# A change to a kernel

A Trainium2 kernel in raw Bass. Each change is traced through the code before it is run; then its result is given, and at the end why.

## The inputs

From the reference program:

~~~python
kernel_name = 'mk_decoder_postln_d4_seqx_r8_f91a09'
~~~

The reference program's inputs, by name, type and shape:

~~~text
x: float32 [16, 128, 256]
ctx_2048: float32 [16, 128, 256]
mask_BxS2_bk0: bool [16, 128]
L0_attn_Wq: float32 [256, 256]
L0_attn_Wk: float32 [256, 256]
L0_attn_Wv: float32 [256, 256]
L0_attn_Wo: float32 [256, 256]
L0_ffn_router_w: float32 [256, 16]
L0_ffn_router_b: float32 [16]
L0_ffn_expert_w: float32 [256, 256]
L0_ffn_expert_b: float32 [256]
L1_attn_w_qkvz: float32 [6144, 256]
L1_attn_w_ba: float32 [32, 256]
L1_attn_conv_w: float32 [4096, 4]
L1_attn_dt_bias: float32 [16]
L1_attn_A_log: float32 [16]
L1_attn_norm_weight: float32 [128]
L1_attn_w_out: float32 [256, 2048]
L1_xattn_time_decay: float32 [256]
L1_xattn_time_first: float32 [256]
L1_ffn_gate_w: float32 [16, 256]
L1_ffn_w_gate: float32 [16, 256, 176]
L1_ffn_w_up: float32 [16, 256, 176]
L1_ffn_w_down: float32 [16, 176, 256]
L1_ffn_sw_gate: float32 [256, 352]
L1_ffn_sw_up: float32 [256, 352]
L1_ffn_sw_down: float32 [352, 256]
L2_attn_wq: float32 [2048, 256]
L2_attn_wk: float32 [512, 256]
L2_attn_wv: float32 [512, 256]
L2_attn_wo: float32 [256, 2048]
L2_xattn_W_qkv: float32 [768, 256]
L2_xattn_W_o: float32 [256, 256]
L2_xattn_beta_q: float32 []
L2_xattn_beta_k: float32 []
L2_xattn_gate: float32 []
L2_xattn_log_tau: float32 []
L2_ffn_w_gate_up: float32 [1408, 256]
L2_ffn_w_down: float32 [256, 704]
L3_attn_w_qkv: float32 [256, 768]
L3_attn_b_qkv: float32 [768]
L3_attn_w_out: float32 [256, 256]
L3_attn_b_out: float32 [256]
L3_xattn_Wh: float32 [2, 128, 128]
L3_xattn_wg_w: float32 [256, 256]
L3_xattn_wo_w: float32 [256, 256]
L3_xattn_gn_gamma: float32 [256]
L3_xattn_gn_beta: float32 [256]
L3_ffn_w1: float32 [1024, 256]
L3_ffn_w2: float32 [256, 1024]
~~~

## The kernel

This version passes the check below. Parts that the changes do not touch are left out, as marked.

~~~python
from contextlib import ExitStack
import math
import numpy as np
import concourse.bass as bass
from concourse import mybir
F32 = mybir.dt.float32
BF16 = mybir.dt.bfloat16
U32 = mybir.dt.uint32
I32 = mybir.dt.int32
U8 = mybir.dt.uint8
ALU = mybir.AluOpType
ACT = mybir.ActivationFunctionType
AX = mybir.AxisListType
B, S, D = 16, 128, 256
DC = D // 128
TOK = B * S
GROUP = 4
NEG = -1.0e30
class Shared:
    def __init__(self, nc, ctx, dram):
        self.nc, self.dram = nc, dram
        self.turn_next = True
        def sb(name, shape, dt=F32):
            return ctx.enter_context(nc.sbuf_tensor(name, shape, dt))
        self.x = sb("x_tok", [128, B, D])
        self.xT = sb("x_chan", [128, DC, TOK])
        self.mem = sb("ctx_tok", [128, B, D])
        self.memT = sb("ctx_chan", [128, DC, TOK])
        self.ident = sb("ident", [128, 128])
        self.identb = sb("identb", [128, 128], BF16)
        self.ones = sb("ones", [128, 128])
        self.ahead = {}
        self.stats = sb("ln_stats_buf", [128, B, 6])
        self.moments = sb("ln_moments_buf", [128, B, 2])
# ... lines 35 to 40 stand in the diff
        flat = t[:, at:at + math.prod(shape)]
        if len(shape) == 1:
            return flat
        if len(shape) == 2:
            return flat.rearrange("p (a b) -> p a b", a=shape[0])
        return flat.rearrange("p (a b c) -> p a b c", a=shape[0], b=shape[1])
    if sublayer is layer1_wkv:
        first = ctx.enter_context(g.nc.sbuf_tensor("weights_ahead", [128, 2048], F32))
        g.ahead.update({
            "l1f_gw": part(first, 0, DC, 32), "l1f_consts": part(first, 64, 538), "l1f_swgu": part(first, 602, DC, 2, SHARED),
            "l2x_wq": part(first, 0, DC, D), "l2x_knobs": part(first, 512, 4)})
# ... lines 52 to 57 left out
class Layer:
# ... lines 59 to 68 left out
    def sb(self, name, shape, dt=F32):
        return self.ctx.enter_context(self.nc.sbuf_tensor(f"{self.name}_{name}", shape, dt))
# ... lines 71 to 73 left out
    def sem_set(self, names):
        return {n: self.sem(n) for n in names.split()}
# ... lines 76 to 80 left out
def pe_turn_x(pe, g, ready, turned, turned_out, first=0, stop=None, elsewhere=0):
    nc = g.nc
    for n in range(first, stop or TURNS) if g.turn_next else ():
        c, t0 = n % DC, n // DC * GROUP
# ... lines 85 to 91 left out
def act_turn_x(act, g, turned, turned_out, first=0, stop=None):
    nc = g.nc
    for n in range(first, stop or TURNS) if g.turn_next else ():
        c, t0 = n % DC, n // DC * GROUP
# ... lines 96 to 122 left out
    V = g.nc.vector
# ... lines 124 to 145 left out
HEADS, HD = 16, 16
PAIR = 2
def per_tile(L, name, shape, dt=F32):
# ... lines 149 to 153 left out
def narrow_attention(nc, g, name, rotary):
    HALF_HEADS = HEADS // 2
    RING = 4
    EARLY = 12
    with Layer(nc, name) as L:
# ... lines 159 to 169 left out
        qT = L.sb("qT", [128, 2, 4, 128])
        kT = L.sb("kT", [128, 2, 4, 128])
        vals = L.sb("vals", [128, RING, HEADS, 32])
# ... lines 173 to 175 left out
        oT = L.sb("oT", [128, DC, 128])
# ... lines 177 to 180 left out
        s = L.sem_set("loaded w_loaded wo_loaded xT0_loaded xT1_loaded xT2_loaded xT3_loaded x_loaded ctx_loaded zeroed ones_made mask_made biased qk_proj v_proj qk_out v_out rope_products roped packed qT_out kT_out "
                      "scores filled maxed shifted exped probs_turned probs_out pv wide_out back inverted normed "
                      "o_turned o_out out added ln_stats ln_mean ln_var ln_sqrt ln_inverted ln_out x_turned x_turned_out")
        ps = g.ps
# ... lines 185 to 191 left out
        def _(sp):
            d = g.dram
            def load_channels(n):
                sp.dma_start(g.xT[:, :, n * 512:(n + 1) * 512], d["xT"][n].rearrange("p (c t) -> p c t", c=DC)).then_inc(s[f"xT{n}_loaded"], 16)
            if rotary:
                load_channels(0)
            sp.dma_start(w[:].rearrange("p c n -> p (c n)"), d[f"{name}_w"]).then_inc(s["w_loaded"], 16)
            if rotary:
                sp.dma_start(g.ident[:], d["ident"]).then_inc(s["loaded"], 16)
                sp.dma_start(ropes[:], d["ropes"]).then_inc(s["loaded"], 16)
            else:
                sp.dma_start(bias[:], d["l3a_bias"].broadcast_to([128, 4 * D])).then_inc(s["loaded"], 16)
                sp.dma_start(fill[:], d["causal_fill"]).then_inc(s["loaded"], 16)
            sp.dma_start(maskf[:], d["causal"]).then_inc(s["loaded"], 16)
# ... lines 206 to 209 left out
            if rotary:
                sp.dma_start(g.x[:].rearrange("p b d -> p (b d)"), d["x"]).then_inc(s["x_loaded"], 16)
                sp.dma_start(g.mem[:].rearrange("p b d -> p (b d)"), d["ctx"]).then_inc(s["ctx_loaded"], 16)
                sp.dma_start(g.memT[:].rearrange("p c t -> p (c t)"), d["ctxT"]).then_inc(s["ctx_loaded"], 16)
                sp.wait_ge(s["ctx_loaded"], 32)
        @block.gpsimd
        def _(pool):
            nc.gpsimd.memset(rot[:], 0.0).then_inc(s["zeroed"], 1)
            nc.gpsimd.memset(vals[:], 1.0).then_inc(s["ones_made"], 1)
            if rotary:
                nc.gpsimd.memset(g.ones[:], 1.0).then_inc(s["ones_made"], 1)
            else:
                pool.wait_ge(s["loaded"], 48)
                nc.gpsimd.tensor_tensor(g.x[:], g.x[:], bc(bias[:, 3 * D:], 1, B), ALU.add).then_inc(s["biased"], 1)
        @block.scalar
        def _(act):
# ... lines 226 to 233 left out
            def values_moved(i):
# ... lines 235 to 237 left out
                A(vals[:, i % RING, :, 0:HD], ps[:, 5, 0:D].rearrange("p (h e) -> p h e", h=HEADS), ACT.Copy).then_inc(s["v_out"], 1)
            def packed(i):
                act.wait_ge(s["packed"], i + 1)
                A(qT[:, i % 2], ps[:, 4, :].rearrange("p (q n) -> p q n", n=128), ACT.Copy).then_inc(s["qT_out"], 1)
                A(kT[:, i % 2], ps[:, 5, :].rearrange("p (q n) -> p q n", n=128), ACT.Copy).then_inc(s["kT_out"], 1)
            def exps(i, h):
                act.wait_ge(s["shifted"], 2 * i + h + 1)
                A(heads(probs, h), heads(shifted, h), ACT.Exp, scale=HD ** -0.5).then_inc(s["exped"], 1)
# ... lines 246 to 251 left out
            def output_moved(i):
                act.wait_ge(s["o_turned"], i + 1)
                A(oT[:], ps[:, 7, 0:D].rearrange("p (c n) -> p c n", c=DC), ACT.Copy).then_inc(s["o_out"], 1)
# ... lines 255 to 363 left out
        def _(pe):
            mm_, turn = nc.tensor.matmul, nc.tensor.transpose
# ... lines 366 to 386 left out
            def scores(i):
                pe.wait_ge(s["qT_out"], i + 1)
                pe.wait_ge(s["kT_out"], i + 1)
                if i:
                    pe.wait_ge(s["probs_out"], 2 * i)
                for n in range(4):
                    mm_(ps[:, n, :], g.identb[:], maskb[:].rearrange("p h n -> p (h n)"), start=True, stop=False)
                for q in range(4):
                    for n in range(4):
                        rows = slice(32 * n, 32 * n + 32)
                        mm = mm_(ps[:, n, q * 128:(q + 1) * 128], qT[rows, i % 2, q, :], kT[rows, i % 2, q, :], start=False, stop=q == 3)
                mm.then_inc(s["scores"], 1)
# ... lines 399 to 470 left out
def layer0_cross(nc, g):
    QUADS = B // GROUP
    EARLY = 12
    with Layer(nc, "l0x") as L:
# ... lines 475 to 484 left out
        ps = g.ps
# ... lines 486 to 500 left out
        def _(pe):
            def scores(q):
                for i in range(q * GROUP, (q + 1) * GROUP):
                    for c in range(DC):
                        mm = nc.tensor.matmul(ps[:, 2 + q, i % 4 * 128:(i % 4 + 1) * 128], g.xT[:, c, i * 128:(i + 1) * 128],
                                              g.memT[:, c, i * 128:(i + 1) * 128], start=c == 0, stop=c == 1)
                mm.then_inc(s["scores"], 1)
# ... lines 508 to 602 left out
def layer0_ffn(nc, g):
    SEGS = 8
    LONG = TOK // SEGS
    with Layer(nc, "l0f") as L:
# ... lines 607 to 626 left out
        gate = L.sb("gate", [128, LONG])
# ... lines 628 to 632 left out
        ps = g.ps
# ... lines 634 to 745 left out
            V.tensor_scalar(above[:], score[:], least[:, 0:1], None, ALU.is_gt).then_inc(s["chain"], 1)
            V.tensor_scalar(equal[:], score[:], least[:, 0:1], None, ALU.is_equal).then_inc(s["chain"], 1)
# ... lines 748 to 800 left out
KH, VH = 8, 16
# ... lines 802 to 808 left out
def layer1_delta(nc, g):
    with Layer(nc, "l1a") as L:
# ... lines 811 to 829 left out
        e, aT, att, al, vt, z, go, oT, uw = (L.sb(n, [128, VH, 128]) for n in "e aT att al vt z go oT uw".split())
# ... lines 831 to 837 left out
        blk_mem, y_mem, yT_mem = (nc.dram_tensor(f"l1a_{n}_mem", (8, VH, BLK, BLK), F32, kind="Internal").ap() for n in ("blk", "y", "yT"))
# ... lines 839 to 850 left out
        ps = g.ps
# ... lines 852 to 1191 left out
        def _(act):
# ... lines 1193 to 1221 left out
            def square(i, h):
# ... lines 1223 to 1325 left out
        def _(v):
# ... lines 1327 to 1332 left out
            def convolve(i, first, step):
                for u in range(first, first + 2):
                    if step == 0:
                        v.wait_ge(s["tap"], 4 * i + u + 1)
                    else:
                        v.wait_ge(s["conv_chain"], 8 * i + 2 * first + 2 * (step - 1) + u % 2 + 1)
# ... lines 1339 to 1347 left out
            v.wait_ge(s["loaded"], 16 * 3)
# ... lines 1349 to 1447 left out
            def gate(i, h):
# ... lines 1449 to 1451 left out
            def sum_gated(i, h):
                v.wait_ge(s["gsq"], 2 * i + h + 1)
                V.tensor_reduce(ss[:, HALF * h:HALF * h + HALF], heads(oT, h), AX.X, ALU.add).then_inc(s["gsum"], 1)
# ... lines 1455 to 1515 left out
            v.wait_ge(s["zeroed"], 3)
# ... lines 1517 to 1544 left out
            for h in range(2):
                gate(last, h)
# ... lines 1547 to 1551 left out
                V.reciprocal(now, now).then_inc(s["g_inverted"], 1)
                v.wait_ge(s["g_inverted"], h + 1)
                V.tensor_tensor(heads(go, h), heads(go, h), bc(now, 2, 128), ALU.mult).then_inc(s["normed"], 1)
            apply(0)
# ... lines 1556 to 1561 stand in the diff
        td = L.sb("td", [128, DC])
        decay, gap, fresh, keep, num, den, qv = (L.sb(n, [128, TOK]) for n in "decay gap fresh keep num den qv".split())
        old, new = (L.sb(n, [128, DC, TOK]) for n in "old new".split())
        top, aa, bb = (L.sb(n, [128, TOK + 1]) for n in "top aa bb".split())
# ... lines 1566 to 1572 stand in the diff
        START = -1.0e38
        QUADS = B // GROUP
# ... lines 1575 to 1587 stand in the diff
                sp.dma_start(g.moe_sums[n].rearrange("(t p) n -> p t n", p=128), bc(zero[:], 1, B + 1)).then_inc(s["sums_cleared"], 16)
# ... lines 1589 to 1602 stand in the diff
                else:
                    pe.wait_ge(s["y_made"], 2 + n % QUADS // 2)
                    pe.wait_ge(s["added"], n - QUADS + 1)
                for j in range(GROUP):
# ... lines 1607 to 1611 left out
            pe_turn_x(pe, g, s["ln_out"], s["x_turned"], s["x_turned_out"], first=TURNS // 2, elsewhere=EARLY)
        @block.scalar
        def _(act):
            A = nc.scalar.activation
            def slopes(c):
                act.wait_ge(s["slopes_made"], 1)
# ... lines 1618 to 1626 stand in the diff
                act.wait_ge(s["keep_arg"], c + 1)
                A(keep[:], keep[:], ACT.Exp, scale=-1.0).then_inc(s["keep_made"], 1)
                if c == 0:
                    slopes(1)
                    act.wait_ge(s["knots_made"], 1)
                A(new[:, c], gap[:], ACT.Relu, bias=less[:, c:c + 1], scale=-1.0).then_inc(s["new_arg"], 1)
                A(old[:, c], gap[:], ACT.Relu, bias=tf[:, c:c + 1]).then_inc(s["old_arg"], 1)
                act.wait_ge(s["new_arg"], c + 1)
# ... lines 1635 to 1640 stand in the diff
                    act.wait_ge(s["den_made"], 2 * c + h + 1)
                    A(piece(den, h), piece(den, h), ACT.Ln).then_inc(s["den_ln"], 1)
# ... lines 1643 to 1648 stand in the diff
            act_sqrt(act, g, s, EARLY, B, 2)
            act_turn_x(act, g, s["x_turned"], s["x_turned_out"])
        @block.vector
        def _(v):
            V = nc.vector
            count = [0]
            def link(ins):
                count[0] += 1
                ins.then_inc(s["chain"], 1)
                v.wait_ge(s["chain"], count[0])
            starts = slice(0, TOK, S)
            now = slice(1, TOK + 1)
            def find_gap(c):
                k = g.xT[:, c, :]
                v.wait_ge(s["slopes"], c + 1)
                link(V.memset(decay[:, starts], START))
                V.tensor_tensor_scan(top[:, now], decay[:], k, 0.0, ALU.add, ALU.max).then_inc(s["top_made"], 1)
                v.wait_ge(s["top_made"], c + 1)
                link(V.tensor_tensor(gap[:], k, top[:, 0:TOK], ALU.subtract))
                link(V.memset(gap[:, starts], -START))
            def weights_of_state(c):
                w = td[:, c:c + 1]
                V.tensor_scalar(fresh[:], gap[:], w, 0.0, ALU.subtract, ALU.min).then_inc(s["fresh_arg"], 1)
                V.tensor_scalar(keep[:], gap[:], w, 0.0, ALU.subtract, ALU.max).then_inc(s["keep_arg"], 1)
            def scans(c):
                v.wait_ge(s["fresh_made"], c + 1)
                V.tensor_tensor(fv[:], fresh[:], g.memT[:, c, :], ALU.mult).then_inc(s["fv_made"], 1)
                v.wait_ge(s["keep_made"], c + 1)
# ... lines 1677 to 1686 left out
            v.wait_ge(s["exped"], 1)
            V.tensor_scalar(td[:], td[:], -1.0, None, ALU.mult).then_inc(s["slopes_made"], 1)
            V.tensor_scalar(less[:], tf[:], -1.0, None, ALU.mult).then_inc(s["knots_made"], 1)
# ... lines 1690 to 1695 left out
            v.wait_ge(s["old_made"], 1)
            link(V.tensor_tensor(den[:], old[:, 0], bb[:, 0:TOK], ALU.mult))
            V.tensor_tensor(den[:], den[:], new[:, 0], ALU.add).then_inc(s["den_made"], 2)
            V.tensor_tensor(qv[:], new[:, 0], g.memT[:, 0, :], ALU.mult).then_inc(s["qv_made"], 1)
# ... lines 1700 to 1708 left out
            v.wait_ge(s["old_made"], 2)
# ... lines 1710 to 1713 left out
            V.tensor_tensor(qv[:], new[:, 1], g.memT[:, 1, :], ALU.mult).then_inc(s["qv_made"], 1)
# ... lines 1715 to 1738 left out
def layer1_moe(nc, g):
    QUADS = B // GROUP
    CHUNKS = (128, 128, SHARED - 256)
    SLOT_HI, SLOT_LO = 8, 16
    RING = 8
    EARLY = 12
    BATCH = EXPERTS // 4
    with Layer(nc, "l1f") as L:
# ... lines 1747 to 1765 left out
        before = L.sb("before", [128, EXPERTS, B + 1], BF16)
# ... lines 1767 to 1794 left out
        s = L.sem_set("next_loaded swd_loaded tabled score_padded taken_padded restart_ones restart_made oneb_made zeroed "
# ... lines 1796 to 1800 left out
        w_loaded = [L.sem(f"w{n}_loaded") for n in range(4)]
        fetched = [L.sem(f"fetched{e}") for e in range(EXPERTS)]
        y_loaded = [L.sem(f"y{q}_loaded") for q in range(QUADS)]
        ps = g.ps
        block = L.block()
        @block.sync
        def _(sp):
            d = g.dram
            sp.dma_start(rows_by_tile[:, 0:B, 0:D], g.x[:]).then_inc(s["x_put"], 16)
            sp.wait_ge(s["zeroed"], 1)
            sp.dma_start(rows_in[TOK:TOK + 128, :], zero[:]).then_inc(s["pad_put"], 16)
            for n in range(4):
# ... lines 1813 to 1815 left out
                sp.dma_start(wgu[:, e].rearrange("p e c h n -> p (e c h n)"), d["l1f_wgu"][n]).then_inc(w_loaded[n], 16)
                sp.dma_start(wd1[:, e, :].rearrange("p e n -> p (e n)"), d["l1f_wd1"][n]).then_inc(w_loaded[n], 16)
# ... lines 1818 to 1828 left out
            sp.dma_start(g.ahead["l2a_wk"][:], d["l2a_wk"].rearrange("(c p) (h n) -> p c h n", p=128, h=KV)).then_inc(s["next_loaded"], 16)
            sp.dma_start(g.ahead["l2a_wv"][:], d["l2a_wv"].rearrange("(c p) n -> p c n", p=128)).then_inc(s["next_loaded"], 16)
            sp.dma_start(g.ahead["l2a_wq"][:], d["l2a_wq"].rearrange("(c p) (h n) -> p c h n", p=128, h=16)).then_inc(s["next_loaded"], 16)
            sp.dma_start(g.memT[:].rearrange("p c t -> p (c t)"), d["ctxT"]).then_inc(s["restored"], 16)
            sp.wait_ge(s["next_loaded"], 48)
            sp.wait_ge(s["restored"], 16)
        @block.gpsimd
        def _(pool):
            P = nc.gpsimd
            P.memset(score[:, :, EXPERTS:], 2.0).then_inc(s["score_padded"], 1)
            P.memset(zero[:], 0.0).then_inc(s["zeroed"], 1)
# ... lines 1840 to 1844 left out
            def gather(e):
                P.indirect_dma_start(xe[:, e % RING, :], None, rows_in, bass.IndirectOffsetOnAxis(slot[:, e:e + 1], 0),
                                     bounds_check=TOK + 127, oob_is_err=False).then_inc(fetched[e], 16)
# ... lines 1848 to 1853 left out
            for e in range(EXPERTS):
# ... lines 1855 to 1860 left out
                P.indirect_dma_start(g.moe_sums[e % 2], bass.IndirectOffsetOnAxis(slot[:, e:e + 1], 0), ye[:, e, :], None,
                                     bounds_check=TOK + 127, oob_is_err=True, compute_op=ALU.add).then_inc(summed_up, 16)
# ... lines 1863 to 2145 left out
KV = 4
def layer2_attention(nc, g):
    with Layer(nc, "l2a") as L:
# ... lines 2149 to 2152 left out
        qT = L.sb("qT", [128, HEADS, 128])
        kT = L.sb("kT", [128, KV, 128])
        vals = L.sb("vals", [128, KV, 128])
        ready = L.sb("ready", [128, KV, 128])
        oT = L.sb("oT", [128, HEADS, 128])
# ... lines 2158 to 2166 left out
        ps = g.ps
# ... lines 2168 to 2259 left out
        def _(v):
# ... lines 2261 to 2313 left out
            def weight_rounded(m):
                wt, part, outs, n = matrices[m]
                data = staged[:, 0:chunked(wt, part) * outs].rearrange("p (c m) -> p c m", m=outs)
                into = wt.q1T if part == 1 else wt.q2T
# ... lines 2318 to 2337 left out
        def _(pe):
            mm_, turn = nc.tensor.matmul, nc.tensor.transpose
# ... lines 2340 to 2353 left out
            def scores(i, h):
                pe.wait_ge(s["k_out"], i + 1)
                pe.wait_ge(s["q_out"], i * 2 + (h + 1))
                for q in (2 * h, 2 * h + 1):
                    for k in range(4):
                        mm = mm_(ps[:, q, k * 128:(k + 1) * 128], qT[:, 4 * q + k, :], kT[:, (4 * q + k) // SHARE, :], start=True, stop=True)
                mm.then_inc(s["scores"], 1)
# ... lines 2361 to 2409 left out
def layer2_cross(nc, g):
    GROUPS = ((0, 4), (4, 8), (8, 12), (12, 14), (14, 16))
    QUADS = B // GROUP
    EARLY = 14
    with Layer(nc, "l2x") as L:
# ... lines 2415 to 2418 left out
        qT = L.sb("qT", [128, DC, TOK])
# ... lines 2420 to 2427 left out
        oT = L.sb("oT", [128, B, DC, 128])
        s = L.sem_set("wo_loaded knobs_exp queries q_out coef_made scores sc_out chain maxed exped kept inverted normed "
                      "probs_turned probs_out read o_out out moved ln_stats ln_mean ln_var ln_sqrt ln_out x_turned x_turned_out")
        ps = g.ps
# ... lines 2432 to 2437 left out
        def _(pe):
            for q in range(QUADS):
# ... lines 2440 to 2454 left out
                mm.then_inc(s["scores"], 1)
            pe.wait_ge(s["wo_loaded"], 16)
            pe.wait_ge(s["sc_out"], QUADS)
            for n, (t0, t1) in enumerate(GROUPS):
# ... lines 2459 to 2466 left out
                for k in range(t0 // 2, t1 // 2):
# ... lines 2468 to 2473 left out
                    mm.then_inc(s["read"], 1)
# ... lines 2475 to 2487 left out
        def _(act):
            A = nc.scalar.activation
            def queries_moved(q):
                for m in range(DC):
                    act.wait_ge(s["queries"], q * DC + m + 1)
                    A(qT[:, m, q * 512:(q + 1) * 512], ps[:, (q * DC + m) % 2, :], ACT.Copy).then_inc(s["q_out"], 1)
            def scores_moved(q):
                act.wait_ge(s["scores"], q + 1)
# ... lines 2496 to 2498 left out
            def exps(n):
# ... lines 2500 to 2503 left out
                ins.then_inc(s["exped"], 1)
# ... lines 2505 to 2510 left out
            def attended(n):
# ... lines 2512 to 2514 left out
                for k in range(t0 // 2, t1 // 2):
                    act.wait_ge(s["read"], k + 1)
                    A(oT[:, 2 * k:2 * k + 2, :, :].rearrange("p a c n -> p (a c n)"), ps[:, 5 + k % 2, :], ACT.Copy).then_inc(s["o_out"], 1)
# ... lines 2518 to 2540 left out
        def _(v):
            V = nc.vector
            count = [0]
            def link(ins):
                count[0] += 1
                ins.then_inc(s["chain"], 1)
                v.wait_ge(s["chain"], count[0])
# ... lines 2548 to 2554 left out
            def select(n):
# ... lines 2556 to 2569 left out
                v.wait_ge(s["exped"], n + 1)
# ... lines 2571 to 2601 left out
class Quantised:
    def __init__(self, nc, ctx, name, inner, halves):
        self.name, self.inner, self.up, self.ternary = name, inner, inner * halves, halves == 1
        self.chunks = [min(128, inner - k) for k in range(0, inner, 128)]
        def sb(part, shape, dt=F32):
            return ctx.enter_context(nc.sbuf_tensor(f"{name}_{part}", shape, dt))
# ... lines 2608 to 2611 left out
        self.spread = [nc.dram_tensor(f"{name}_spread{n}", (2, m), F32, kind="Internal").ap() for n, m in ((1, self.up), (2, D))]
# ... lines 2613 to 2616 left out
def quantised_ffn(nc, g, wt):
# ... lines 2618 to 2620 left out
    QUADS = B // GROUP
    EARLY = 12
    with Layer(nc, wt.name) as L:
# ... lines 2624 to 2637 left out
        s = L.sem_set("next_loaded const chain x_scaled xq_done xq_turned xqT_done up gu_done act_done h_product h_max h_scale h_inverse "
# ... lines 2639 to 2647 left out
        @block.sync
        def _(sp):
            if g.turn_next:
                d = g.dram
# ... lines 2652 to 2658 stand in the diff
                    sp.dma_start(g.out[t0:t1].rearrange("b s d -> s b d"), g.x[:, t0:t1, :]).then_inc(s["stored"], 16)
                sp.wait_ge(s["stored"], 64)
        @block.gpsimd
        def _(pool):
# ... lines 2663 to 2766 left out
        def _(v):
            V = nc.vector
            count = [0]
            def link(ins):
                count[0] += 1
                ins.then_inc(s["chain"], 1)
                v.wait_ge(s["chain"], count[0])
# ... lines 2774 to 2843 left out
RH = 2
def layer3_attention(nc, g):
    HALF_HEADS = HEADS // 2
    RING = 4
    QUADS = B // GROUP
    EARLY = 12
    TILES = 4
    with Layer(nc, "l3a") as L:
# ... lines 2852 to 2858 left out
        qT = [L.sb(f"qT{n}", [128, 2, GROUP * S]) for n in range(2)]
        kT = [L.sb(f"kT{n}", [128, 2, 2, GROUP * S]) for n in range(2)]
        vals = L.sb("vals", [128, RING, HEADS, 32])
# ... lines 2862 to 2864 left out
        oT = L.sb("oT", [128, DC, 128])
# ... lines 2866 to 2869 left out
        s = L.sem_set("loaded wo_loaded shifts_made ones_made mask_made biased qk_proj qk_out v_proj v_out "
                      "scores filled maxed shifted exped probs_turned probs_out pv wide_out back inverted normed "
                      "o_turned o_out out added ln_stats ln_mean ln_var ln_sqrt ln_inverted ln_out x_turned x_turned_out")
        ps = g.ps
# ... lines 2874 to 2882 left out
        def _(sp):
            d = g.dram
            sp.dma_start(bias[:], d["l3a_bias"].broadcast_to([128, 2 * D])).then_inc(s["loaded"], 16)
            sp.dma_start(fill[:], d["causal_fill"]).then_inc(s["loaded"], 16)
            sp.dma_start(maskf[:], d["causal"]).then_inc(s["loaded"], 16)
# ... lines 2888 to 2895 left out
        def _(act):
            A = nc.scalar.activation
            def qk_moved(n):
                act.wait_ge(s["qk_proj"], n + 1)
                now, m = n // TILES % 2, n % TILES // 2
                if n % 2 == 0:
                    A(qT[now][:, m, :], ps[:, qk_bank(n), :], ACT.Identity, bias=shifts[:, m:m + 1]).then_inc(s["qk_out"], 1)
# ... lines 2903 to 2907 left out
            def exps(i, h):
                act.wait_ge(s["shifted"], 2 * i + h + 1)
                A(heads(probs, h), heads(shifted, h), ACT.Exp, scale=HD ** -0.5).then_inc(s["exped"], 1)
# ... lines 2911 to 2916 left out
            def output_moved(i):
                act.wait_ge(s["o_turned"], i + 1)
                A(oT[:], ps[:, 7, 0:D].rearrange("p (c n) -> p c n", c=DC), ACT.Copy).then_inc(s["o_out"], 1)
# ... lines 2920 to 2951 left out
        def _(v):
# ... lines 2953 to 2968 left out
            def fill_future(i, h):
                v.wait_ge(s["scores"], i + 1)
# ... lines 2971 to 2991 left out
            v.wait_ge(s["loaded"], 48)
# ... lines 2993 to 2996 left out
            for i in range(B):
                if i:
                    v.wait_ge(s["exped"], 2 * i)
# ... lines 3000 to 3020 left out
        def _(pe):
            mm_, turn = nc.tensor.matmul, nc.tensor.transpose
# ... lines 3023 to 3039 left out
            def scores(i):
                if i % GROUP == 0:
                    pe.wait_ge(s["qk_out"], (i // GROUP + 1) * TILES)
                if i:
                    pe.wait_ge(s["filled"], 2 * i)
                qt, kt = qT[i // GROUP % 2], kT[i // GROUP % 2]
                now = slice(i % GROUP * 128, (i % GROUP + 1) * 128)
                for n in range(4):
                    mm_(ps[:, n, :], g.identb[:], maskb[:].rearrange("p h n -> p (h n)"), start=True, stop=False)
                for q in range(4):
                    for n in range(4):
                        rows = slice(32 * n, 32 * n + 32)
                        mm = mm_(ps[:, n, q * 128:(q + 1) * 128], qt[rows, q // 2, now], kt[rows, q // 2, q % 2, now], start=False, stop=q == 3)
                mm.then_inc(s["scores"], 1)
            def turn_probs(i, n):
                pe.wait_ge(s["exped"], 2 * i + n // 2 + 1)
# ... lines 3056 to 3092 left out
            for n in range(TILES):
                project_qk(n)
                if n == 1:
                    pe.wait_ge(s["loaded"], 48)
# ... lines 3097 to 3100 left out
            for i in range(B):
# ... lines 3102 to 3119 left out
                if i + 1 < B:
                    scores(i + 1)
# ... lines 3122 to 3129 left out
            turn_output(B - 1)
            output(B - 1)
            pe_turn_x(pe, g, s["ln_out"], s["x_turned"], s["x_turned_out"])
def layer3_retention(nc, g):
# ... lines 3134 to 3164 stand in the diff
            for n, name in enumerate(("l3x_gamma", "l3x_beta")):
                sp.dma_start(gb[:, n, :], d[name].broadcast_to([128, D])).then_inc(s["gb_loaded"], 16)
        @block.gpsimd
        def _(pool):
            P = nc.gpsimd
            pool.wait_ge(s["gb_loaded"], 32)
            for q in range(QUADS):
                quad = gates[:, q * GROUP:(q + 1) * GROUP, :]
                pool.wait_ge(s["gate_out"], 2 * q + 2)
                if q >= 2:
                    pool.wait_ge(s["centred"], q - 1)
                P.tensor_tensor(slopes[q % 2][:], quad, bc(gb[:, 0, :], 1, GROUP), ALU.mult).then_inc(s["sloped"], 1)
                pool.wait_ge(s["sloped"], q + 1)
                P.tensor_tensor(quad, quad, bc(gb[:, 1, :], 1, GROUP), ALU.mult).then_inc(s["offset"], 1)
# ... lines 3179 to 3202 stand in the diff
                    for i in (2 * n, 2 * n + 1):
                        for c in range(DC):
                            mm = mm_(ps[:, 2 + n % 2, i % 2 * D:(i % 2 + 1) * D], g.xT[:, c, i * 128:(i + 1) * 128], wg[:, c, :], start=c == 0, stop=c == 1)
                    mm.then_inc(s["gate"], 1)
            def attend(q):
                if q == 0:
                    pe.wait_ge(s["chain"], 4)
                for h in range(RH):
                    if q:
                        pe.wait_ge(s["read_out"], RH * (q - 1) + h + 1)
                    mm_(ps[:, h, :], att[:, h, :], vals[:, h, q * GROUP:(q + 1) * GROUP, :].rearrange("p b n -> p (b n)"),
                        start=True, stop=True).then_inc(s["read"], 1)
# ... lines 3215 to 3224 left out
            def output(q):
                for n in (2 * q, 2 * q + 1):
                    pe.wait_ge(s["o_turned_out"], n + 1)
                    if n >= 2:
                        pe.wait_ge(s["added"], 2 * n - 2)
                    for i in (2 * n, 2 * n + 1):
# ... lines 3231 to 3245 stand in the diff
            gate(1)
            attend(1)
            gate(2)
            attend(2)
            gate(3)
# ... lines 3251 to 3256 left out
        def _(act):
            A = nc.scalar.activation
            def gate_kept(q):
                for n in (2 * q, 2 * q + 1):
                    act.wait_ge(s["gate"], n + 1)
                    A(gates[:, 2 * n:2 * n + 2, :].rearrange("p t n -> p (t n)"), ps[:, 2 + n % 2, :], ACT.Relu).then_inc(s["gate_out"], 1)
            def attended(q):
                for h in range(RH):
                    act.wait_ge(s["read"], RH * q + h + 1)
                    A(o[:, q * GROUP:(q + 1) * GROUP, h * 128:(h + 1) * 128], ps[:, h, :].rearrange("p (b n) -> p b n", b=GROUP),
                      ACT.Copy).then_inc(s["read_out"], 1)
            def group_sqrt(q):
                act.wait_ge(s["gn_var"], q + 1)
                A(rstd[:, q * GROUP:(q + 1) * GROUP], rstd[:, q * GROUP:(q + 1) * GROUP], ACT.Sqrt).then_inc(s["gn_sqrt"], 1)
            def turned(q):
# ... lines 3272 to 3280 stand in the diff
            gate_kept(1)
            attended(1)
            group_sqrt(0)
            gate_kept(2)
# ... lines 3285 to 3300 left out
        def _(v):
            V = nc.vector
            count = [0]
            def link(ins):
                count[0] += 1
                ins.then_inc(s["chain"], 1)
                v.wait_ge(s["chain"], count[0])
            def group_stats(q):
                t0, t1 = q * GROUP, (q + 1) * GROUP
                v.wait_ge(s["read_out"], RH * (q + 1))
# ... lines 3311 to 3319 left out
            def group_gated(q):
# ... lines 3321 to 3323 left out
                v.wait_ge(s["sloped"], q + 1)
                for t in range(t0, t1):
                    ins = V.scalar_tensor_tensor(o[:, t, :], o[:, t, :], g.moments[:, t, 0:1], slopes[q % 2][:, t - t0, :], ALU.subtract, ALU.mult)
# ... lines 3327 to 3329 left out
                v.wait_ge(s["offset"], q + 1)
# ... lines 3331 to 3344 left out
            def normalise(t0, t1, part):
                v.wait_ge(s["ln_sqrt"], part)
                V.reciprocal(g.rstd[:, t0:t1], g.rstd[:, t0:t1]).then_inc(s["ln_inverted"], 1)
                v.wait_ge(s["ln_inverted"], part)
# ... lines 3349 to 3358 stand in the diff
            link(V.tensor_scalar(neg[:], att[:], -1.0, None, ALU.mult))
            link(V.tensor_tensor(att[:], att[:], neg[:], ALU.max))
            link(V.tensor_scalar(att[:], att[:], 1.0, None, ALU.max))
# ... lines 3362 to 3379 left out
def build_decoder(nc, dram, out, sublayers):
# ... lines 3381 to 3429 left out
def layouts(a):
# ... lines 3431 to 3440 left out
    wv = w[:, 2 * D:].reshape(D, HEADS, HD)[:, places].reshape(D, D)
    t["l3a_w"] = by_partition(np.concatenate([w[:, :2 * D], wv], 1))
    t["l3a_wo"] = by_partition(a["L3_attn_w_out"].reshape(HEADS, HD, D)[places].reshape(D, D))
    t["l3a_bias"] = np.concatenate([b[2 * D:].reshape(HEADS, HD)[places].reshape(-1), a["L3_attn_b_out"]]).reshape(1, -1)
    t["l3a_shifts"] = np.concatenate([b[:D].reshape(2, 128).T, b[D:2 * D].reshape(2, 128).T], 1)
    t["mask"] = a["mask_BxS2_bk0"]
    for n in ("L0_ffn_router_b", "L0_ffn_expert_b"):
        t[n] = a[n].reshape(1, -1)
    t["l0f_rw"] = np.pad(a["L0_ffn_router_w"], ((0, 0), (0, 32 - ROUTED)))
    t["L0_ffn_expert_w"] = a["L0_ffn_expert_w"]
    for n in ("L1_xattn_time_first", "L1_xattn_time_decay"):
        t[n] = a[n].reshape(DC, 128).T
    t["l2a_wq"], t["l2a_wk"], t["l2a_wv"], t["l2a_wo"] = (a[f"L2_attn_{n}"].T for n in ("wq", "wk", "wv", "wo"))
    t["l2x_wq"], t["l2x_wo"] = by_partition(a["L2_xattn_W_qkv"][:D].T), by_partition(a["L2_xattn_W_o"].T)
    t["l2x_knobs"] = np.stack([a[f"L2_xattn_{n}"] for n in ("beta_q", "beta_k", "gate", "log_tau")]).reshape(1, 4)
    for name, first, second in (("l2f", "L2_ffn_w_gate_up", "L2_ffn_w_down"), ("l3f", "L3_ffn_w1", "L3_ffn_w2")):
        down = a[second]
        t[f"{name}_w1"], t[f"{name}_w1T"] = a[first].reshape(128, -1), by_partition(a[first].T)
# ... lines 3459 to 3465 stand in the diff
    t["l1a_wp"], t["l1a_wz"] = w[..., :512].reshape(KH, 128, -1), w[..., 512:].reshape(KH, 128, -1)
    ba = a["L1_attn_w_ba"].reshape(KH, 2, 2, D)
    t["l1a_wba"] = np.concatenate([ba[:, 0].reshape(VH, D), ba[:, 1].reshape(VH, D)]).T
    cw = a["L1_attn_conv_w"].reshape(QKV, 128, CONV)
    t["l1a_conv"] = np.concatenate([np.stack([cw[KH:2 * KH], cw[:KH]], 1).reshape(-1, 128, CONV), cw[2 * KH:]]).reshape(-1, CONV)
    t["l1a_dt"], t["l1a_alog"] = a["L1_attn_dt_bias"].reshape(1, VH), a["L1_attn_A_log"].reshape(1, VH)
    t["l1a_nw"] = a["L1_attn_norm_weight"].reshape(128, 1)
    t["l1a_wo"] = a["L1_attn_w_out"].T.reshape(KH, 2, 128, D).transpose(0, 2, 1, 3).reshape(KH, 128, -1)
# ... lines 3474 to 3476 left out
    t["l1f_swd"] = swd.reshape(3, 128, D).transpose(1, 0, 2).reshape(128, -1)
    gu = np.stack([a["L1_ffn_w_gate"], a["L1_ffn_w_up"]], 2).reshape(4, EXPERTS // 4, DC, 128, 2, INNER)
    t["l1f_wgu"] = gu.transpose(0, 3, 1, 2, 4, 5).reshape(4, 128, -1)
    wd = a["L1_ffn_w_down"].reshape(4, EXPERTS // 4, INNER, D).transpose(0, 2, 1, 3)
    t["l1f_wd0"], t["l1f_wd1"] = wd[:, :128].transpose(1, 0, 2, 3).reshape(128, -1), wd[:, 128:].reshape(4, INNER - 128, -1)
    return t
def kernel(**inputs):
# ... lines 3484 to 3488 left out
    arrays, dram = {}, {}
    for name, a in {**layouts(inputs), **shape_constants()}.items():
# ... lines 3491 to 3493 left out
        dram[name] = nc.dram_tensor(f"in_{name}_dram", a.shape, dt, kind="ExternalInput").ap()
# ... lines 3495 to 3498 left out
~~~

## The check

Each version is built for the chip and then run in the instruction-level simulator with its race detector on. The run must end, and the outputs must be finite and agree with the reference within bounds. A version can fail by a data race, a semaphore race, a deadlock, NaN or inf, wrong values, a read of memory that it has not written, or a refusal by the build. The simulator fills memory that was never written with NaN and refuses most reads of bytes that still belong to an earlier tile.

## Change 1, to the kernel above

~~~diff
--- before.py
+++ after.py
@@ -35,6 +35,8 @@
         self.rstd = sb("ln_rstd_buf", [128, B])
         self.scratch = sb("ln_scratch", [128, 1])
         self.moe_sums = [nc.dram_tensor(f"moe_sums{n}", (TOK + 128, D), F32, kind="Internal").ap() for n in range(2)]
+        self.keys_ahead = nc.dram_tensor("l3x_keys_ahead", (128, RH * TOK), F32, kind="Internal").ap()
+        self.vals_ahead = nc.dram_tensor("l3x_vals_ahead", (128, RH * TOK), F32, kind="Internal").ap()
         self.ps = ctx.enter_context(nc.psum_tensor("banks", [128, 8, 512], F32))
 def hold(ctx, g, sublayer):
     def part(t, at, *shape):
@@ -1556,6 +1558,7 @@
             for h in range(2):
                 add(last, h)
             layer_norm(1, True)
+PARCELS = 4
 def layer1_wkv(nc, g):
     with Layer(nc, "l1x") as L:
         tf = L.sb("tf", [128, DC])
@@ -1566,7 +1569,11 @@
         fv = L.sb("fv", [128, TOK])
         less = L.sb("less", [128, DC])
         zero = L.sb("zero", [128, D])
-        s = L.sem_set("loaded next_loaded zeroed sums_cleared wd_loaded exped slopes_made knots_made slopes chain top_made fresh_arg keep_arg new_arg old_arg fresh_made keep_made new_made old_made "
+        wh = L.sb("wh", [128, RH, 128])
+        whT = L.sb("whT", [128, RH, 128])
+        square = L.sb("square", [128, RH, 128])
+        parcel = L.sb("parcel", [128, PARCELS, 512])
+        s = L.sem_set("wh_loaded squared square_out made parcelled sent loaded next_loaded zeroed sums_cleared wd_loaded exped slopes_made knots_made slopes chain top_made fresh_arg keep_arg new_arg old_arg fresh_made keep_made new_made old_made "
                       "fv_made a_scanned b_scanned qv_made num_made den_made den_ln den_inverted y_made y_turned added "
                       "ln_stats ln_mean ln_var ln_sqrt ln_inverted ln_lowered ln_applied ln_out x_turned x_turned_out")
         ps = g.ps
@@ -1575,13 +1582,18 @@
         EARLY = B // 2
         shift = L.sb("shift", [128, B])
         HALF_TOK = TOK // 2
+        SENT = 2 * RH * QUADS
         block = L.block()
+        def ahead_bank(n):
+            return (6, 7, 0, 1)[n % PARCELS]
         def piece(t, h):
             return t[:, h * HALF_TOK:(h + 1) * HALF_TOK]
         @block.sync
         def _(sp):
             sp.dma_start(tf[:], g.dram["L1_xattn_time_first"]).then_inc(s["loaded"], 16)
             sp.dma_start(td[:], g.dram["L1_xattn_time_decay"]).then_inc(s["loaded"], 16)
+            sp.dma_start(wh[:].rearrange("p h n -> p (h n)"), g.dram["l3x_wh"]).then_inc(s["wh_loaded"], 16)
+            sp.dma_start(whT[:].rearrange("p h n -> p (h n)"), g.dram["l3x_whT"]).then_inc(s["wh_loaded"], 16)
             sp.dma_start(g.mem[:].rearrange("p b d -> p (b d)"), g.dram["l1f_wd0"]).then_inc(s["wd_loaded"], 16)
             sp.wait_ge(s["zeroed"], 1)
             for n in range(2):
@@ -1589,14 +1601,36 @@
             sp.dma_start(g.ahead["l1f_gw"][:].rearrange("p c n -> p (c n)"), g.dram["l1f_gw"]).then_inc(s["next_loaded"], 16)
             sp.dma_start(g.ahead["l1f_consts"][:], g.dram["l1f_consts"]).then_inc(s["next_loaded"], 16)
             sp.dma_start(g.ahead["l1f_swgu"][:].rearrange("p c h n -> p (c h n)"), g.dram["l1f_swgu"]).then_inc(s["next_loaded"], 16)
+            for n in range(SENT):
+                into = (g.vals_ahead, g.keys_ahead)[n // (RH * QUADS)]
+                k = n % (RH * QUADS)
+                sp.wait_ge(s["parcelled"], n + 1)
+                sp.dma_start(into[:, k * 512:(k + 1) * 512], parcel[:, n % PARCELS, :]).then_inc(s["sent"], 16)
             sp.wait_ge(s["sums_cleared"], 32)
             sp.wait_ge(s["wd_loaded"], 16)
             sp.wait_ge(s["next_loaded"], 48)
+            sp.wait_ge(s["sent"], 16 * SENT)
         @block.gpsimd
         def _(pool):
             nc.gpsimd.memset(zero[:], 0.0).then_inc(s["zeroed"], 1)
         @block.tensor
         def _(pe):
+            pe.wait_ge(s["wh_loaded"], 32)
+            for h in range(RH):
+                mm = nc.tensor.matmul(ps[:, 2, h * 128:(h + 1) * 128], whT[:, h, :], whT[:, h, :], start=True, stop=True)
+            mm.then_inc(s["squared"], 1)
+            for n in range(SENT):
+                h, q = n // QUADS % RH, n % QUADS
+                if n >= PARCELS:
+                    pe.wait_ge(s["parcelled"], n - PARCELS + 1)
+                if n < RH * QUADS:
+                    for j in range(GROUP):
+                        t = q * GROUP + j
+                        mm = nc.tensor.matmul(ps[:, ahead_bank(n), j * 128:(j + 1) * 128], g.memT[:, h, t * 128:(t + 1) * 128], wh[:, h, :], start=True, stop=True)
+                else:
+                    pe.wait_ge(s["square_out"], 1)
+                    mm = nc.tensor.matmul(ps[:, ahead_bank(n), :], square[:, h, :], g.memT[:, h, q * 512:(q + 1) * 512], start=True, stop=True)
+                mm.then_inc(s["made"], 1)
             for n in range(DC * QUADS):
                 if n < QUADS:
                     pe.wait_ge(s["y_made"], 1)
@@ -1618,9 +1652,18 @@
                 if c:
                     act.wait_ge(s["top_made"], c)
                 A(decay[:], g.xT[:, c, :], ACT.Identity, scale=0.0, bias=td[:, c:c + 1]).then_inc(s["slopes"], 1)
+            def parcels(first, stop):
+                for n in range(first, stop):
+                    act.wait_ge(s["made"], n + 1)
+                    if n >= PARCELS:
+                        act.wait_ge(s["sent"], 16 * (n - PARCELS + 1))
+                    A(parcel[:, n % PARCELS, :], ps[:, ahead_bank(n), :], ACT.Copy).then_inc(s["parcelled"], 1)
             act.wait_ge(s["loaded"], 32)
             A(td[:], td[:], ACT.Exp).then_inc(s["exped"], 1)
             slopes(0)
+            act.wait_ge(s["squared"], 1)
+            A(square[:].rearrange("p h n -> p (h n)"), ps[:, 2, 0:RH * 128], ACT.Copy).then_inc(s["square_out"], 1)
+            parcels(0, 3)
             for c in range(DC):
                 act.wait_ge(s["fresh_arg"], c + 1)
                 A(fresh[:], fresh[:], ACT.Exp).then_inc(s["fresh_made"], 1)
@@ -1635,6 +1678,8 @@
                 A(new[:, c], new[:, c], ACT.Exp, scale=-1.0).then_inc(s["new_made"], 1)
                 act.wait_ge(s["old_arg"], c + 1)
                 A(old[:, c], old[:, c], ACT.Exp, scale=-1.0).then_inc(s["old_made"], 1)
+                if c == 0:
+                    parcels(3, 7)
                 if c:
                     A(g.scratch[:], g.ones[:, 0:1], ACT.Ln)
                 for h in range(2):
@@ -1643,6 +1688,8 @@
                 for h in range(2):
                     act.wait_ge(s["den_ln"], 2 * c + h + 1)
                     A(piece(den, h), piece(den, h), ACT.Exp, scale=-1.0).then_inc(s["den_inverted"], 1)
+                if c == 0:
+                    parcels(7, SENT)
             A(g.scratch[:], g.ones[:, 0:1], ACT.Sqrt)
             act_sqrt(act, g, s, 0, EARLY, 1)
             act_apply(act, g, s, shift, 0, EARLY)
@@ -2652,7 +2699,9 @@
                 sp.dma_start(g.ahead["l3a_w"][:].rearrange("p c n -> p (c n)"), d["l3a_w"]).then_inc(s["next_loaded"], 16)
                 sp.dma_start(g.ahead["l3a_shifts"][:], d["l3a_shifts"]).then_inc(s["next_loaded"], 16)
                 sp.dma_start(g.ahead["head_parity"][:], d["head_parity"]).then_inc(s["next_loaded"], 16)
-                sp.wait_ge(s["next_loaded"], 48)
+                sp.dma_start(g.memT[:].rearrange("p c t -> p (c t)"), g.keys_ahead).then_inc(s["next_loaded"], 16)
+                sp.dma_start(g.mem[:].rearrange("p b d -> p (b d)"), g.vals_ahead).then_inc(s["next_loaded"], 16)
+                sp.wait_ge(s["next_loaded"], 80)
             if not g.turn_next:
                 for t0, t1 in ((0, 4), (4, 8), (8, 12), (12, 16)):
                     sp.wait_ge(s["ln_out"], t1)
@@ -3134,31 +3183,27 @@
     QUADS = B // GROUP
     EARLY = 12
     with Layer(nc, "l3x") as L:
-        wh = L.sb("wh", [128, RH, 128])
         wg = L.sb("wg", [128, DC, D])
         wo = L.sb("wo", [128, DC, D])
         decay = L.sb("decay", [128, RH, 128])
         gb = L.sb("gb", [128, 2, D])
-        qT = L.sb("qT", [128, RH, TOK])
-        kT = L.sb("kT", [128, RH, TOK])
-        vals = L.sb("vals", [128, RH, B, 128])
+        keys = g.memT
+        vals = g.mem[:].rearrange("p b d -> p (b d)").rearrange("p (h b n) -> p h b n", h=RH, b=B)
         att = L.sb("att", [128, RH, 128])
         neg = L.sb("neg", [128, RH, 128])
         o = L.sb("o", [128, B, D])
         gates = g.ahead["l3x_gates"]
         slopes = [g.ahead[f"l3x_slopes{n}"] for n in range(2)]
         rstd = L.sb("rstd", [128, B])
-        oT = qT[:].rearrange("p h (a c n) -> p (h a) c n", c=DC, n=128)
-        s = L.sem_set("wh_loaded w_loaded gb_loaded proj proj_out vals_made vals_out scores chain read read_out gate gate_out sloped offset "
+        oT = L.sb("oT", [128, B, DC, 128])
+        s = L.sem_set("w_loaded gb_loaded scores chain read read_out gate gate_out sloped offset "
                       "gn_stats gn_mean gn_var gn_sqrt gn_inverted centred gated o_turned o_turned_out out added "
                       "ln_stats ln_mean ln_var ln_sqrt ln_inverted ln_out x_turned x_turned_out")
         ps = g.ps
         block = L.block()
-        PROJ = [(dst, src, h, t) for h in range(RH) for dst, src in ((kT, g.memT), (qT, g.xT)) for t in range(QUADS)]
         @block.sync
         def _(sp):
             d = g.dram
-            sp.dma_start(wh[:], d["l3x_wh"].rearrange("h p n -> p h n")).then_inc(s["wh_loaded"], 16)
             sp.dma_start(decay[:], d["retention_decay"]).then_inc(s["w_loaded"], 16)
             sp.dma_start(wg[:], d["l3x_wg"].rearrange("(c p) n -> p c n", p=128)).then_inc(s["w_loaded"], 16)
             sp.dma_start(wo[:], d["l3x_wo"].rearrange("(c p) n -> p c n", p=128)).then_inc(s["w_loaded"], 16)
@@ -3179,24 +3224,14 @@
         @block.tensor
         def _(pe):
             mm_ = nc.tensor.matmul
-            def vals_of(n):
-                h, t0 = n // QUADS, n % QUADS * GROUP
-                if n >= 2:
-                    pe.wait_ge(s["vals_out"], n - 1)
-                for t in range(GROUP):
-                    mm = mm_(ps[:, 2 + n % 2, t * 128:(t + 1) * 128], g.memT[:, h, (t0 + t) * 128:(t0 + t + 1) * 128],
-                             wh[:, h, :], start=True, stop=True)
-                mm.then_inc(s["vals_made"], 1)
             def scores(h):
-                pe.wait_ge(s["proj_out"], (h + 1) * 2 * QUADS)
                 for i in range(B):
-                    mm = mm_(ps[:, 4 + h, 0:128], kT[:, h, i * 128:(i + 1) * 128], qT[:, h, i * 128:(i + 1) * 128],
+                    mm = mm_(ps[:, 4 + h, 0:128], keys[:, h, i * 128:(i + 1) * 128], g.xT[:, h, i * 128:(i + 1) * 128],
                              start=i == 0, stop=i == B - 1)
                 mm.then_inc(s["scores"], 1)
             def gate(q):
                 if q == 0:
                     pe.wait_ge(s["w_loaded"], 48)
-                    pe.wait_ge(s["vals_out"], RH * QUADS)
                 for n in (2 * q, 2 * q + 1):
                     if n >= 2:
                         pe.wait_ge(s["gate_out"], n - 1)
@@ -3231,15 +3266,7 @@
                         for c in range(DC):
                             mm = mm_(ps[:, 4 + n % 2, i % 2 * D:(i % 2 + 1) * D], oT[:, i, c, :], wo[:, c, :], start=c == 0, stop=c == 1)
                     mm.then_inc(s["out"], 1)
-            pe.wait_ge(s["wh_loaded"], 16)
-            for n, (_, src, h, t) in enumerate(PROJ):
-                if n >= 2:
-                    pe.wait_ge(s["proj_out"], n - 1)
-                mm_(ps[:, n % 2, :], wh[:, h, :], src[:, h, t * 512:(t + 1) * 512], start=True, stop=True).then_inc(s["proj"], 1)
-                if n % 2:
-                    vals_of(n // 2)
-                if n == 2 * QUADS + 1:
-                    scores(0)
+            scores(0)
             scores(1)
             gate(0)
             attend(0)
@@ -3272,9 +3299,6 @@
                 for n in (2 * q, 2 * q + 1):
                     act.wait_ge(s["o_turned"], n + 1)
                     A(oT[:, 2 * n:2 * n + 2, :, :].rearrange("p a c n -> p (a c n)"), ps[:, 6 + n % 2, :], ACT.Copy).then_inc(s["o_turned_out"], 1)
-            for n, (dst, _, h, t) in enumerate(PROJ):
-                act.wait_ge(s["proj"], n + 1)
-                A(dst[:, h, t * 512:(t + 1) * 512], ps[:, n % 2, :], ACT.Copy).then_inc(s["proj_out"], 1)
             A(g.scratch[:], g.ones[:, 0:1], ACT.Sqrt)
             gate_kept(0)
             attended(0)
@@ -3349,10 +3373,6 @@
                 for t in range(t0, t1):
                     V.tensor_scalar(g.x[:, t, :], g.x[:, t, :], g.moments[:, t, 0:1], g.rstd[:, t:t + 1],
                                     ALU.subtract, ALU.mult).then_inc(s["ln_out"], 1)
-            for n in range(RH * QUADS):
-                h, t0 = n // QUADS, n % QUADS * GROUP
-                v.wait_ge(s["vals_made"], n + 1)
-                V.tensor_copy(vals[:, h, t0:t0 + GROUP, :], ps[:, 2 + n % 2, :].rearrange("p (b n) -> p b n", b=GROUP)).then_inc(s["vals_out"], 1)
             v.wait_ge(s["w_loaded"], 48)
             v.wait_ge(s["scores"], RH)
             link(V.tensor_tensor(att[:], ps[:, 4:6, 0:128], decay[:], ALU.mult))
@@ -3459,7 +3479,9 @@
         t[f"{name}_w2"] = down.reshape(128, -1)
         padded = np.pad(down.T, ((0, -down.shape[1] % 128), (0, 0)))
         t[f"{name}_w2T"] = padded.reshape(-1, 128, D).transpose(1, 0, 2).reshape(128, -1)
-    t["l3x_wh"], t["l3x_wg"], t["l3x_wo"] = a["L3_xattn_Wh"], a["L3_xattn_wg_w"], a["L3_xattn_wo_w"]
+    wh = a["L3_xattn_Wh"]
+    t["l3x_wh"], t["l3x_whT"] = (w.reshape(128, -1) for w in (wh.transpose(1, 0, 2), wh.transpose(2, 0, 1)))
+    t["l3x_wg"], t["l3x_wo"] = a["L3_xattn_wg_w"], a["L3_xattn_wo_w"]
     t["l3x_gamma"], t["l3x_beta"] = a["L3_xattn_gn_gamma"].reshape(1, D), a["L3_xattn_gn_beta"].reshape(1, D)
     heads = a["L1_attn_w_qkvz"].reshape(KH, 6, 128, D)
     w = heads[:, [1, 0, 2, 3, 4, 5]].reshape(KH, 768, DC, 128).transpose(0, 3, 2, 1)
~~~

### Trace

1. Hunks in order.
- Shared: two Internal DRAM tensors, keys_ahead and vals_ahead, (128, 4096).
- layer1_wkv: PARCELS = 4; buffers wh, whT, square, parcel; semaphores wh_loaded, squared, square_out, made, parcelled, sent; SENT = 16; ahead_bank gives 6, 7, 0, 1.
- l1x sync: weight loads, 16 parcel stores, a final wait on sent 256.
- l1x tensor: square in bank 2, then 16 groups. l1x scalar: square copy, parcels (0,3), (3,7), (7,16).
- quantised_ffn with turn_next: reload memT and mem, next_loaded 80.
- layer3_retention: projection, values and their semaphores go; keys, vals become memT, mem; oT is its own buffer.
- layouts: l3x_wh and l3x_whT are flat.

2. Is the algebra equal? Before, kT = wh.T @ memT and qT = wh.T @ xT, so kT.T @ qT = mem · wh · wh.T · xT. Now `whT[:, h, :], whT[:, h, :]` gives whT.T @ whT = wh · wh.T, which is symmetric. `square[:, h, :], g.memT[...]` gives wh·wh.T·memT, and its transpose times xT is the same product. The layouts (1,0,2) → [p,h,n] and (2,0,1) → [n,h,p] match. Both contract over 128 partitions.

3. Are the offsets equal? For n = 0, h = 0 and q = 0, DRAM columns 0:512. For n = 6, h = 1 and q = 2, columns 3072:3584; the new view "(h b n)" puts h=1, b=8 at 2048 + 1024 = 3072. For n = 15, k = 7, keys columns 3584:4096, which is memT c=1, tokens 1536:2048. Layout is right.

4. Space in l1x, in bytes per partition. Shared: 65536 for x, xT, mem, memT; 1280 for ident, identb, ones; 580 small; 8192 weights_ahead. Layer: seven TOK buffers 57344; old and new 32768; top, aa, bb 24588; fv 8192; zero 1024; small ones about 88. That is 199592. New: 3 × 1024 + 8192 = 11264, total 210856. The Trainium skill's SBUF page gives about 208 KiB usable, 212992. About 2,000 bytes are left, above small padding. It fits on the visible names.

5. PSUM in l1x. PE groups 0 to 3 go to banks 6, 7, 0, 1 with no wait. Group 4 waits parcelled 1 and reuses bank 6, which ACT has copied. Group 15 waits parcelled 12 and reuses bank 1 after parcel 11. The square in bank 2 is read by ACT; PE waits square_out 1 at n = 8 before going on. The banks of the y transposes are left out. If they are 2 to 5, nothing meets; the last parcels 12 to 15 lie in 6, 7, 0, 1 and PE does not wait for their copies before transposing. This stays open on unseen lines.

6. Does anything hang? ACT does parcels 0, 1, 2 after squared, then waits fresh_arg 1, which the vector engine raises after slopes(0); slopes comes before. PE stalls at n = 7 on parcelled 4 until ACT reaches parcels(3,7), which needs only made 4. Then made 8 follows parcelled 4, and so on up to 16. Sync reaches the parcel loop after zeroed and issues without waiting for compute other than parcelled. y_made needs den_inverted, which ACT raises before parcels(7, SENT), and PE has no obligation to vector before. No cycle appears.

7. Does every reuse of a parcel slot wait for the store that reads it? The store is `sp.dma_start(into[...], parcel[:, n % PARCELS, :]).then_inc(s["sent"], 16)`, after only parcelled n + 1. The reuse is `act.wait_ge(s["sent"], 16 * (n - PARCELS + 1))`. At n = 4 ACT waits sent 16 and then overwrites slot 0. By then stores 0, 1 and 2 are issued, and 3 may be, with nothing between them but parcelled waits. All add to one semaphore.

8. Can sent reach 16 without store 0? The skill's DMA page says completion is not FIFO per issuing engine, that each of the engines posts its own +1, and it warns against two in-flight DMAs sharing a semaphore: early completions of a later one fill the count. So sent 16 can be eight from store 0 and eight from store 1. ACT would then write slot 0 while store 0 still reads it.
- Middle trip n = 7: wait 64, with stores 0 to 6 potentially issued; 64 can come from any of the seven.
- Last n = 15: wait 192, with up to 15 issued, so still ambiguous.
No other wait gates sync to one outstanding store. The line `sp.wait_ge(s["sent"], 16 * SENT)` is at the end only and is a full total. The suspicion holds: different increments can meet the wait.

9. Other shared DMA semaphores: wh_loaded waits 32, the full total; next_loaded waits 80 = 5 × 16, full; w_loaded 48 full. These are unambiguous.

10. Reloads in l2f. memT and mem are overwritten in that layer; l2x read memT earlier, and the l1x layer end waits sent 256, so DRAM is written. Whether l2f or l3a use mem is in left-out lines. In l3x, scores(0) and scores(1) read keys and xT with no wait, both settled in earlier layers. vals_out was the only other removed wait; gate's bank 2 and 3 no longer hold values. `pe.wait_ge(s["chain"], 4)` still covers att. oT [128, 16, 2, 128] matches its uses.

11. Does memT still hold ctx while parcels 8 to 15 read it in l1x? qv of c=1 multiplies memT[:, 1], so it is not overwritten before that; y's place is left out.

12. Weighing. Algebra, offsets, space and progress close. The sent waits, first at n = 4 in parcels(3, 7), can be met by increments of different outstanding stores, on the code as printed. The semaphore ambiguity is structural, while the overwrite of a slot still being read is its possible consequence. The forecast is a semaphore race on sent, met before any question about left-out banks.

Verdict before the run: it fails with a semaphore race (chance of passing: 19 in 100).

### Result

The version failed with a semaphore race.

~~~text
SemaphoreRace: Activation (I-13135) waits for semaphore $105 l1x_sent >= 16, which can be met by SP (I-12910) (incremented it to 16) and also by SP (I-12914) (incremented it to 48): on hardware the wait may pass after either.
~~~

## Trying a fix

Steps 7 and 8 found this: Activation's `sent` >= 16 is the n = 4 reuse of slot 0, and SP's increments to 16 and 48 come from different outstanding stores. A repair must count each parcel slot's stores separately, leaving up to four stores in flight.

~~~diff
--- before.py
+++ after.py
@@ -1574,5 +1574,5 @@
         square = L.sb("square", [128, RH, 128])
         parcel = L.sb("parcel", [128, PARCELS, 512])
-        s = L.sem_set("wh_loaded squared square_out made parcelled sent loaded next_loaded zeroed sums_cleared wd_loaded exped slopes_made knots_made slopes chain top_made fresh_arg keep_arg new_arg old_arg fresh_made keep_made new_made old_made "
+        s = L.sem_set("wh_loaded squared square_out made parcelled sent0 sent1 sent2 sent3 loaded next_loaded zeroed sums_cleared wd_loaded exped slopes_made knots_made slopes chain top_made fresh_arg keep_arg new_arg old_arg fresh_made keep_made new_made old_made "
                       "fv_made a_scanned b_scanned qv_made num_made den_made den_ln den_inverted y_made y_turned added "
                       "ln_stats ln_mean ln_var ln_sqrt ln_inverted ln_lowered ln_applied ln_out x_turned x_turned_out")
@@ -1606,9 +1606,10 @@
                 k = n % (RH * QUADS)
                 sp.wait_ge(s["parcelled"], n + 1)
-                sp.dma_start(into[:, k * 512:(k + 1) * 512], parcel[:, n % PARCELS, :]).then_inc(s["sent"], 16)
+                sp.dma_start(into[:, k * 512:(k + 1) * 512], parcel[:, n % PARCELS, :]).then_inc(s[f"sent{n % PARCELS}"], 16)
             sp.wait_ge(s["sums_cleared"], 32)
             sp.wait_ge(s["wd_loaded"], 16)
             sp.wait_ge(s["next_loaded"], 48)
-            sp.wait_ge(s["sent"], 16 * SENT)
+            for n in range(PARCELS):
+                sp.wait_ge(s[f"sent{n}"], 16 * (SENT // PARCELS))
         @block.gpsimd
         def _(pool):
@@ -1657,5 +1658,5 @@
                     act.wait_ge(s["made"], n + 1)
                     if n >= PARCELS:
-                        act.wait_ge(s["sent"], 16 * (n - PARCELS + 1))
+                        act.wait_ge(s[f"sent{n % PARCELS}"], 16 * (n // PARCELS))
                     A(parcel[:, n % PARCELS, :], ps[:, ahead_bank(n), :], ACT.Copy).then_inc(s["parcelled"], 1)
             act.wait_ge(s["loaded"], 32)
~~~

Parcel n waits for all n // 4 earlier stores of its slot. The next store there needs `parcelled` n + 1, which follows that wait, so its increment cannot be counted early. Each final total is 4 × 16 = 64. The patch adds three semaphores and no buffer. Left-out users of `g.mem`, `g.memT` and the PSUM banks could still hold a fault that the first one hid, but the printed order shows none, so passing is likely. Chance of passing: 80 in 100.

The patched version passed the check.

The run confirms that one count per slot closes the race; the patched version was not run on a chip. It cures the fault: a slot's next store follows Activation's wait on that slot, and up to four stores still overlap. It gives up nothing of the change, only three more semaphores. SP's four closing waits replace the single total and were not tried alone. The left-out users of `g.mem`, `g.memT` and the banks raised no fault. A count per slot is not the only repair, as the "must" before the patch suggests: SP could wait on `sent` for every earlier store before it issues the next, which would leave one store in flight; that was not tried.

## Why change 1 failed

The deciding rule comes from the Trainium skill's DMA page: two DMAs in flight should not share a semaphore that a wait reads at a partial count, because such a count does not say whose data has moved.

Before the change these lines did not exist. Keys and values were made inside layer3_retention and kept in SBUF, with compute semaphores such as `proj_out` and `vals_out` as the order.

On a chip. A chip can be harmed: completion is not FIFO and early engine completions of a later DMA fill the count. ACT could then overwrite a slot still being read, and wrong values would reach DRAM (not run).

The trace in hindsight. The forecast was right. Steps 7 and 8 decided it.

Step 6 is loose in "which needs only made 4": that holds for parcel 3, which raises parcelled 4, but the whole of `parcels(3, 7)` waits made 4 to 7 and, for n = 4 to 6, sent 16, 32 and 48. Its clause on `den_inverted` holds for c = 0 only; for c = 1 ACT raises it after `parcels(7, SENT)`.

Step 7 says too much in "stores 0, 1 and 2 are issued": ACT has raised parcelled for them, but no wait of ACT shows that SP has issued all three; they may be issued, which is enough for the race.

Step 10 is false in "vals_out was the only other removed wait": waits on `proj_out`, `proj`, `vals_made` and `wh_loaded` also went from l3x.

Steps 5, 10 and 11 leaned on left-out lines. The patched version keeps that code, so in the simulator the banks, the space, progress and the early reloads of `memT` and `mem` are settled. No second fault was named.

To carry over. When a wait takes a partial count of a semaphore that several DMAs raise, as in a ring whose slots are reused on a running count, check that each increment it does not count is ordered after the wait or after the increments that it counts. If one is ordered after neither, the count does not identify the DMA that the wait is for.
